# A change to a kernel

A Trainium2 kernel in raw Bass. Each change is traced through the code before it is run; then its result is given, and at the end why.

## The inputs

From the reference program:

~~~python
kernel_name = 'mk_gnn_resnorm_d4_gnn_r32_61b624'
~~~

The reference program's inputs, by name, type and shape:

~~~text
x: float32 [3125, 64]
src: int32 [100000]
dst: int32 [100000]
edge_attr_64: float32 [100000, 64]
edge_type_8: int32 [100000]
L0_gnn_W_self: float32 [64, 64]
L0_gnn_b_self: float32 [64]
L0_gnn_W: float32 [8, 64, 64]
L0_gnn_att_src: float32 [8, 64]
L0_gnn_att_dst: float32 [8, 64]
L0_gnn_bias: float32 [8, 64]
L1_gnn_weight1: float32 [64, 64]
L1_gnn_weight2: float32 [64, 64]
L2_gnn_W_msg: float32 [3, 64, 64]
L2_gnn_W_self: float32 [3, 64, 64]
L2_gnn_b: float32 [3, 64]
L3_gnn_u: float32 [16, 32]
L3_gnn_W1: float32 [128, 128]
L3_gnn_b1: float32 [128]
L3_gnn_W2: float32 [128, 128]
L3_gnn_b2: float32 [128]
L3_gnn_Wa: float32 [128, 224]
L3_gnn_ba: float32 [128]
L3_gnn_Wb: float32 [64, 128]
L3_gnn_bb: float32 [64]
~~~

## The kernel

This version passes the check below. Parts that the changes do not touch are left out, as marked.

~~~python
from contextlib import ExitStack
import concourse.bass as bass
from concourse import mybir
from concourse.alu_op_type import AluOpType as ALU
ACT = mybir.ActivationFunctionType
AX = mybir.AxisListType.X
F32 = mybir.dt.float32
BF16 = mybir.dt.bfloat16
F16 = mybir.dt.float16
I32 = mybir.dt.int32
U32 = mybir.dt.uint32
P = 128
N = 3125
E = 100000
D = 64
R = 8
# ... lines 17 to 26 left out
B = 8
# ... lines 28 to 33 left out
TW = D + 2
# ... lines 35 to 45 left out
BIG = float(2.0 ** 100)
SLOPE = 0.2
EPS = 1e-5
CW = 512
DC = -(-NP // CW)
RING = 6
LONG = 4 * RING
# ... lines 53 to 58 left out
WHOLE = (NB0 - RING) // LONG
# ... lines 60 to 66 left out
assert RING + LONG * WHOLE + 4 <= NB0 and 2 * P * B <= 2048 and NB0 <= P
class Steps:
    def __init__(self, eng, sem):
        self.eng, self.sem, self.n = eng, sem, 0
# ... lines 71 to 86 left out
def edge_keys(nc, k):
    with Stage(nc) as c:
        def sb(name, shape, dt=F32):
            return c.enter_context(nc.sbuf_tensor(name, shape, dt))
        def sem(name):
            return c.semaphore(name)
# ... lines 93 to 143 left out
        score = sb("score", [P, NT, 2, R])
# ... lines 145 to 178 left out
        def _(pool):
            step = Steps(pool, const_step)
            nc.gpsimd.iota(k.iota_row[:], [[1, P]], base=0, channel_multiplier=0,
# ... lines 182 to 184 left out
            nc.gpsimd.iota(k.iota_low[:], [[1, P]], base=0, channel_multiplier=0,
# ... lines 186 to 233 left out
        def _(dve):
# ... lines 235 to 248 left out
            v.tensor_tensor(high_hot[:], high[:].unsqueeze(2).to_broadcast([P, 784, 16]),
                            k.iota_row[:, 0:16].unsqueeze(1).to_broadcast([P, 784, 16]),
                            ALU.is_equal).then_inc(hot_ready, 1)
            v.tensor_tensor(low_hot[:], low[:].unsqueeze(2).to_broadcast([P, 784, 16]),
                            k.iota_row[:, 0:16].unsqueeze(1).to_broadcast([P, 784, 16]),
                            ALU.is_equal).then_inc(hot_ready, 1)
# ... lines 255 to 301 left out
            for i, (counts, w) in enumerate(((cnt, GW), (cnt3, GW // 8))):
# ... lines 303 to 321 left out
                if i == 0:
                    step(v.tensor_scalar(scrap[:], ends[:], 0.0, float(SLOTS), ALU.is_equal, ALU.mult))
# ... lines 324 to 346 left out
        def _(act):
# ... lines 348 to 350 left out
            for t in range(NT):
# ... lines 352 to 355 left out
                nc.scalar.copy(rows[:, t % 4, :, D + 1:TW], s_ps[:, t % 2, 0:R].unsqueeze(2)).then_inc(row_ready, 1)
                nc.scalar.copy(score[:, t], s_ps[:, t % 2, 0:2 * R].rearrange("p (w r) -> p w r", w=2)).then_inc(row_ready, 1)
# ... lines 358 to 360 left out
            for w in range(2):
                act.dma_start(k.score_row[w].rearrange("(t p r) -> p t r", p=P, r=R),
                              score[:, :, w, :]).then_inc(score_written, 16)
# ... lines 364 to 398 left out
def node_tables(nc, k):
    with Stage(nc) as c:
        def sb(name, shape, dt=F32):
            return c.enter_context(nc.sbuf_tensor(name, shape, dt))
        def sem(name):
            return c.semaphore(name)
# ... lines 405 to 446 left out
        def _(dve):
# ... lines 448 to 457 left out
            for a in range(2):
                step(v.tensor_scalar(visit_hot[:, a, :], group_b[0:100, :], hundred[0:100, a:a + 1], None, ALU.is_equal))
# ... lines 460 to 462 left out
            step(v.tensor_scalar(fresh, fresh, -BIG, None, ALU.mult))
# ... lines 464 to 470 left out
            step(v.tensor_tensor(k.pre[:], k.pre[:], bias_sum[:].unsqueeze(1).to_broadcast([P, NT, D]), ALU.add))
# ... lines 472 to 480 left out
def group_records(nc, k):
    with Stage(nc) as c:
        def sb(name, shape, dt=F32):
            return c.enter_context(nc.sbuf_tensor(f"gr_{name}", shape, dt))
        def sem(name):
            return c.semaphore(f"gr_{name}")
# ... lines 487 to 496 left out
        before = c.enter_context(nc.psum_tensor("gr_before", [P, CW], F32))
# ... lines 498 to 552 left out
        def _(dve):
# ... lines 554 to 556 left out
            def body(j, first):
                ch.wait()
                v.tensor_tensor(hot[:], k.group_f[:, bass.ds(j, 1)].to_broadcast([P, GW]), iota_group[:],
                                ALU.is_equal).then_inc(hot_ready, 1)
                dve.wait_ge(counted, j + 1)
                ch.step(v.tensor_tensor(places[:], before[:, 0:GW], next_place[:], ALU.add))
                ch(v.scalar_tensor_tensor(scrap[:], places[:], 1.0, hot[:], ALU.mult, ALU.mult, accum_out=place[:]))
                ch.step(v.tensor_tensor(next_place[:], column[:, 0:GW], next_place[:], ALU.add))
                if not first:
                    dve.wait_ge(placed, j * 32)
                v.tensor_copy(place_i[:], place[:]).then_inc(place_ready, 1)
            with dve.If(disorder(mybir.EngineType.DVE) > 0):
                v.tensor_copy(next_place[:], k.starts[:]).then_inc(step_sem, 1)
                dve.wait_ge(masks_ready, 3)
                ch.begin(1)
                body(0, True)
                with dve.Fori(1, EC) as j:
                    ch.begin(j * steps + 1)
                    body(j, False)
            with dve.Else():
                dve.sem_inc(skipped, 1)
class Chain:
    def __init__(self, eng, sem):
        self.eng, self.sem, self.base, self.n = eng, sem, 0, 0
    def begin(self, base):
        self.base, self.n = base, 0
    def __call__(self, ins):
        self.n += 1
        ins.then_inc(self.sem, 1)
    def wait(self, back=0):
        self.eng.wait_ge(self.sem, self.base + (self.n - back))
    def step(self, ins):
        self(ins)
        self.wait()
class Turn:
    def __init__(self, o, it=None):
        self.o, self.it = o, it
    def __call__(self, per, more=0):
        return self.o * per + more if self.it is None else self.it * (LONG * per) + (self.o * per + more)
    def round(self, d):
        r = (self.o + d) // RING
        return r if self.it is None else self.it * (LONG // RING) + r
    def pairs(self, d):
        r = (self.o + d) // 2
        return r if self.it is None else self.it * (LONG // 2) + r
    def has(self, d):
        return self.it is not None or 0 <= self.o + d < NB0
    def after(self, d):
        return self.o >= d
def turns(eng, first, step):
    for o in range(first, RING):
        step(Turn(o))
    with eng.Fori(0, WHOLE) as it:
        for o in range(LONG):
            step(Turn(RING + o, it))
    for o in range(RING + LONG * WHOLE, NB0 + 2):
        step(Turn(o))
def attention(nc, k):
    with Stage(nc) as c:
        def sb(name, shape, dt=F32):
            return c.enter_context(nc.sbuf_tensor(f"at_{name}", shape, dt))
        def ps(name, shape, dt=F32):
            return c.enter_context(nc.psum_tensor(name, shape, dt))
        def sem(name):
            return c.semaphore(f"at_{name}")
        rec = sb("rec_s", [P, RING, B, MW])
        hs = sb("hs", [P, RING, B, TW])
        key = sb("key", [P, 2, 2, B])
        miss = sb("miss", [P, 2, B, P])
        far = sb("far", [P, 2, B, P])
        low_hot = sb("src_low_hot", [P, 2, B, P], F16)
        pair_hot = sb("pair_hot", [P, 2, B, SW], F16)
        count = sb("count_s", [P, 2, B + 1, SW], F16)
        hit = sb("hit", [P, 2, B, P])
        hit_t = sb("hit_t", [P, 2, B, P], BF16)
        run = sb("run", [P, 2, B, 2])
        lrelu = sb("lrelu", [P, 2, B, 2])
        best_rest = sb("best_rest", [P, 2, B])
        pick = sb("pick", [P, 2, 6, B], BF16)
        drawn = sb("drawn", [P, 2, B, 2])
        fade_in = sb("fade_in", [P, 2, B])
# ... lines 638 to 649 stand in the diff
        parts_step = sem("parts_step")
        hot_ready, far_ready, masked_ready, top_ready = (sem("hot_ready"), sem("far_ready"), sem("masked_ready"),
                                                            sem("top_ready"))
        hit_ready, hit_t_ready, fade_asked, fade_ready = (sem("hit_ready"), sem("hit_t_ready"), sem("fade_asked"),
                                                          sem("fade_ready"))
        pick_ready, picked_ready, zed_taken, weight_asked = (sem("pick_ready"), sem("picked_ready"), sem("zed_taken"),
                                                             sem("weight_asked"))
        weight_ready, hw_ready, sums_ready, acc_step = (sem("weight_ready"), sem("hw_ready"), sem("sums_ready"),
                                                        sem("acc_step"))
        near_ready, count_ready, count_written = (sem("near_ready"), sem("count_ready"),
# ... lines 660 to 665 stand in the diff
        A_LOOP = LONG // RING
        PARTS = WHOLE * A_LOOP
        @block.sync
        def _(sp):
            def load(n, d):
                s = (n.o + d) % RING
                _, offs = nc.values_load_multi_w_load_instructions(
                    k.att_row[0:1, 0, bass.ds(n(B, d * B), B)], engines=[mybir.EngineType.SP],
                    min_val=0, max_val=EP, skip_runtime_bounds_check_because="clamped to the table's end")
                if n.after(RING - d):
                    sp.wait_ge(gathered[s], n.round(d) * (16 * B))
                    sp.sem_inc(passed, 1)
                    sp.wait_ge(hot_ready, n(1, d + 1 - RING))
                for u in range(B):
                    sp.dma_start(rec[:, s, u, :], k.meta[bass.ds(offs[u], P), :]).then_inc(rec_loaded[s], 16)
            def records(part, rows):
                to = nc.values_load_multi_w_load_instructions(
                    k.aside_i[0:1, 0:1], engines=[mybir.EngineType.SP], min_val=0, max_val=EP + P,
                    skip_runtime_bounds_check_because="0 or EP + P")[1][0]
                sp.dma_start(k.attr[bass.ds(to + part * CR, rows), :].rearrange("(p r) f -> p (r f)", p=P),
                             k.edge_attr[bass.ds(part * CR, rows), :].rearrange("(p r) f -> p (r f)", p=P)
                             ).then_inc(rec_written, 16)
            def step(n):
                if n.has(4):
                    load(n, 4)
                if n.it is not None and n.o % RING == 0:
                    records(n.it * A_LOOP + (n.o // RING - 1), CR)
            for o in range(4):
                load(Turn(o), 0)
            sp.dma_start(k.acc[:], k.table[0:(NG + 1) * P, :].rearrange("(g k) f -> k g f", k=P)).then_inc(acc_loaded, 16)
            turns(sp, 0, step)
            records(PARTS, EP + P - PARTS * CR)
            sp.wait_ge(rec_written, 16 * (PARTS + 1))
            for s in range(2):
                sp.wait_ge(count_written[s], 16 * (NB0 // 2))
        @block.gpsimd
        def _(pool):
            def step(n):
                if not n.has(0):
                    return
                s = n.o % RING
                pool.wait_ge(rec_loaded[s], (n.round(0) + 1) * (16 * B))
                if n.after(RING):
                    pool.wait_ge(hw_ready, n(1, 1 - RING))
                pool.sem_inc(passed, 1)
                for u in range(B):
                    if n.after(LEAD):
                        pool.wait_ge(near_ready, n(B, u + 1 - LEAD * B))
                        pool.sem_inc(passed, 1)
                    pool.indirect_dma_start(hs[:, s, u, :], None, k.table,
                                            bass.IndirectOffsetOnAxis(rec[:, s, u, 0:1].bitcast(U32), 0)
                                            ).then_inc(gathered[s], 16)
            nc.gpsimd.iota(iota_high[:], [[1, NT]], base=0, channel_multiplier=0,
                           allow_small_or_imprecise_dtypes=True).then_inc(iota_ready, 1)
            turns(pool, 0, step)
        @block.scalar
        def _(act):
            a = nc.scalar
            def turned(n, d, h):
                s, half = (n.o + d) % 2, slice(4 * h, 4 * h + 4)
                act.wait_ge(masked_ready, n(2, 2 * d + h + 1))
                if h == 0:
                    if n.after(2 - d):
                        act.wait_ge(picked_ready, n(1, d - 1))
                    a.copy(pick[:, s, 0:3], k.dst_parts[:, :, bass.ds(n(B, d * B), B)]).then_inc(dst_copied, 1)
                a.activation(hit_t[:, s, half], masked[:, half], ACT.Identity, bias=k.ones_f[:, 0:1],
                             scale=1.0 / BIG).then_inc(hit_t_ready, 1)
            def hits(n, h):
                s, half = n.o % 2, slice(4 * h, 4 * h + 4)
                if h == 0:
                    act.wait_ge(far_ready, n(1, 1))
                    if n.after(2):
                        act.wait_ge(sums_ready, n(1, -1))
                a.activation(hit[:, s, half], far[:, s, half], ACT.Identity, bias=k.ones_f[:, 0:1],
                             scale=1.0 / BIG).then_inc(hit_ready, 1)
            def keep(n, d, i):
                if i == 0 and n.after(2 - d):
                    act.wait_ge(count_written[(n.o + d) % 2], n.pairs(d) * 16)
                act.wait_ge(near_ready, n(B, d * B + i + 1))
                a.copy(count[:, (n.o + d) % 2, i, 0:AW], near[:, (n.o + d) % 2, 0:AW]).then_inc(count_ready, 1)
# ... lines 746 to 749 left out
            def step(n):
                if n.has(1):
                    keep(n, 1, 0)
                    keep(n, 1, 1)
                if n.has(-1):
                    act.wait_ge(weight_asked, n(1))
                    a.activation(weight[:, (n.o + 1) % 2], lz[:, (n.o + 1) % 2], ACT.Exp).then_inc(weight_ready, 1)
                if n.has(1):
                    keep(n, 1, 2)
                if n.has(0):
                    hits(n, 0)
                if n.has(1):
                    keep(n, 1, 3)
                if n.has(0):
                    act.wait_ge(fade_asked, n(1, 1))
                    a.activation(fade[:, n.o % 3], fade_in[:, n.o % 2], ACT.Exp).then_inc(fade_ready, 1)
                if n.has(1):
                    keep(n, 1, 4)
                if n.has(0):
                    hits(n, 1)
                if n.has(1):
# ... lines 771 to 778 left out
        def _(pe):
            def scores(n, d, h):
# ... lines 781 to 784 left out
                for u in range(4 * h, 4 * h + 4):
                    t = pe.transpose(masked[:, u, :], far[:, (n.o + d) % 2, u, :], k.ident[:])
# ... lines 787 to 793 left out
                    if n.after(1):
                        pe.wait_ge(zed_taken, n(1))
                for u in range(4 * h, 4 * h + 4):
                    m = pe.matmul(picked[:, 6 * u:6 * u + 6], hit_t[:, s, u, :], pick[:, s, :, u], start=True, stop=True)
                if h == 1:
                    m.then_inc(picked_ready, 1)
            def gather_sums(n, d, h):
                s = (n.o + d) % 2
                if h == 0:
                    pe.wait_ge(hw_ready, n(1, d + 1))
                    pe.wait_ge(hit_ready, n(2, 2 * d + 2))
                    if n.after(1 - d):
                        pe.wait_ge(acc_step, n(B, d * B))
                for u in range(4 * h, 4 * h + 4):
                    m = pe.matmul(sums[:, u // 4, (u % 4) * TW:(u % 4 + 1) * TW], hit[:, s, u, :], hw[:, s, u, :],
                                  start=True, stop=True)
                if h == 1:
                    m.then_inc(sums_ready, 1)
            def carries(n, d):
                s, past = (n.o + d) % 2, (n.o + d + 1) % 2
                _, at = nc.values_load_multi_w_load_instructions(
                    k.start_row[0:1, bass.ds(n(1, d), 1), 0:2].rearrange("a p c -> a (p c)"),
                    engines=[mybir.EngineType.PE], min_val=0, max_val=B,
                    skip_runtime_bounds_check_because="a visit of a batch, or the zeros behind it")
                if n.after(1 - d):
                    pe.wait_ge(count_ready, n(B, d * B))
                    if n.after(2 - d):
                        pe.wait_ge(deg_added, n(1, d - 1))
                else:
                    pe.wait_ge(run_start, 4)
                for i in range(2):
                    pe.matmul(near[:, s, 0:SW], k.carry_by[:, i, :],
                              count[:, past, bass.ds(at[i], 1), :].rearrange("p i c -> p (i c)"), start=(i == 0), stop=False)
            def counts(n, d, i):
                s = (n.o + d) % 2
                if i:
                    pe.wait_ge(count_ready, n(B, d * B + i))
                pe.matmul(near[:, s, 0:SW], low_hot[:, s, i, :], pair_hot[:, s, i, :], start=False,
                          stop=True, skip_group_check=(i > 0)).then_inc(near_ready, 1)
            def step(n):
                if n.has(1):
                    carries(n, 1)
                    pe.wait_ge(hot_ready, n(1, 2))
                    counts(n, 1, 0)
                if n.has(-2):
                    gather_sums(n, -2, 0)
                if n.has(1):
                    counts(n, 1, 1)
                if n.has(-2):
                    gather_sums(n, -2, 1)
                if n.has(1):
                    counts(n, 1, 2)
                    scores(n, 1, 0)
                    counts(n, 1, 3)
                    scores(n, 1, 1)
                    counts(n, 1, 4)
                if n.has(0):
                    picks(n, 0)
                if n.has(1):
                    counts(n, 1, 5)
                if n.has(0):
                    picks(n, 1)
                if n.has(1):
                    counts(n, 1, 6)
                    counts(n, 1, 7)
            turns(pe, -1, step)
        @block.vector
        def _(dve):
            v = nc.vector
            def pairs(n, d, u):
                return v.tensor_scalar(pair_hot[:, (n.o + d) % 2, u, 0:AW], k.iota_wide[:],
                                       rec[:, (n.o + d) % RING, u, 1:2], None, ALU.is_equal)
            def update(groups, n, d, u):
                a = k.acc[:, bass.ds(groups[u], 1), :].rearrange("p g f -> p (g f)")
                if n.after(1 - d) or u:
                    dve.wait_ge(acc_step, n(B, d * B + u))
                v.scalar_tensor_tensor(a, a, fade[:, (n.o + d) % 3, u:u + 1],
                                       sums[:, u // 4, (u % 4) * TW:(u % 4 + 1) * TW], ALU.mult, ALU.add
                                       ).then_inc(acc_step, 1)
            def step(n):
# ... lines 874 to 890 stand in the diff
                    v.tensor_reduce(drawn[:, w], picked[:, 0:6 * B].rearrange("p (u w i) -> p u w i", w=2, i=3), AX,
                                    ALU.add).then_inc(zed_taken, 1)
                if here:
                    dve.wait_ge(top_ready, n(1, 1))
                    v.tensor_tensor_scan(run[:, s].rearrange("p u i -> p (u i)"),
                                         k.fresh[:, vis, :].rearrange("p u i -> p (u i)"),
                                         k.self_top[:, vis, :].rearrange("p u i -> p (u i)"), run[:, w, B - 1, 1:2],
                                         ALU.add, ALU.max).then_inc(best_step, 1)
                if back:
                    dve.wait_ge(zed_taken, n(1))
                    v.tensor_tensor(zed[:, w], hs[:, (n.o - 1) % RING, :, D + 1], drawn[:, w, :, 0], ALU.add).then_inc(zed_step, 1)
                if here:
                    dve.wait_ge(best_step, n(2, 1))
                    v.tensor_tensor(lrelu[:, s], run[:, s], k.dst_v[:, vis].unsqueeze(2).to_broadcast([P, B, 2]),
                                    ALU.add).then_inc(best_step, 1)
                if back:
                    dve.wait_ge(zed_step, n(3, -2))
                    v.scalar_tensor_tensor(zed[:, w], zed[:, w], SLOPE, zed[:, w], ALU.mult, ALU.max).then_inc(zed_step, 1)
                if here:
                    dve.wait_ge(best_step, n(2, 2))
                    v.scalar_tensor_tensor(lrelu[:, s], lrelu[:, s], SLOPE, lrelu[:, s], ALU.mult,
                                           ALU.max).then_inc(parts_step, 1)
                if back:
                    dve.wait_ge(zed_step, n(3, -1))
                    v.tensor_tensor(zed[:, w], zed[:, w], drawn[:, w, :, 1], ALU.subtract).then_inc(zed_step, 1)
                if here:
                    dve.wait_ge(parts_step, n(4, 1))
                    v.tensor_copy(pick[:, s, 3], lrelu[:, s, :, 1]).then_inc(parts_step, 1)
                if back:
                    dve.wait_ge(zed_step, n(3))
                    v.tensor_scalar(lz[:, w], zed[:, w], 0.0, None, ALU.min).then_inc(weight_asked, 1)
                if here:
                    v.tensor_tensor(fade_in[:, s], lrelu[:, s, :, 0], lrelu[:, s, :, 1], ALU.subtract).then_inc(fade_asked, 1)
                    dve.wait_ge(parts_step, n(4, 2))
                    v.tensor_tensor(best_rest[:, s], lrelu[:, s, :, 1], pick[:, s, 3], ALU.subtract).then_inc(parts_step, 1)
                if next2:
                    m, q = n.o % 2, (n.o + 2) % RING
                    dve.wait_ge(rec_loaded[q], (n.round(2) + 1) * (16 * B))
                    if n.after(0):
                        dve.wait_ge(near_ready, n(B, B))
                    v.scalar_tensor_tensor(key[:, m], k.group_v[:, bass.ds(n(B, 2 * B), B)].unsqueeze(1).to_broadcast([P, 2, B]), -float(P),
                                           rec[:, q, :, 4:6].rearrange("p u c -> p c u"), ALU.mult, ALU.add).then_inc(key_step, 1)
                if here:
                    dve.wait_ge(parts_step, n(4, 3))
# ... lines 935 to 941 stand in the diff
                    v.tensor_tensor(pick[:, s, 5], best_rest[:, s], pick[:, s, 4], ALU.subtract).then_inc(pick_ready, 1)
                if next2:
# ... lines 944 to 950 stand in the diff
                if past:
                    groups = nc.values_load_multi_w_load_instructions(
                        k.att_row[0:1, 1, bass.ds(n(B, -2 * B), B)], engines=[mybir.EngineType.DVE],
                        min_val=0, max_val=NG, skip_runtime_bounds_check_because="clamped to the spare group")[1]
                    dve.wait_ge(sums_ready, n(1, -1))
                    dve.wait_ge(fade_ready, n(1, -1))
                for u in range(B):
                    if past:
                        update(groups, n, -2, u)
                    if next2:
                        ins = pairs(n, 2, u)
                        if u == B - 1:
                            ins.then_inc(hot_ready, 1)
                    if back and u == 3:
                        dve.wait_ge(weight_ready, n(1))
                        v.tensor_tensor(hw[:, w], hs[:, (n.o - 1) % RING],
                                        weight[:, w].unsqueeze(2).to_broadcast([P, B, TW]), ALU.mult).then_inc(hw_ready, 1)
            v.memset(k.zero_f[:], 0.0).then_inc(run_start, 1)
            v.memset(run[:, 1, B - 1, 1:2], -BIG).then_inc(run_start, 1)
            v.memset(count[:, :, B, :], 0.0).then_inc(run_start, 1)
            v.memset(count[:, :, 0:B, AW:SW], 0.0).then_inc(run_start, 1)
# ... lines 972 to 977 stand in the diff
            dve.wait_ge(deg_added, NB0)
def finish_attention(nc, k):
    with Stage(nc) as c:
        def sb(name, shape, dt=F32):
            return c.enter_context(nc.sbuf_tensor(name, shape, dt))
        def sem(name):
            return c.semaphore(name)
        inv = sb("inv", [P, NG - 1])
        by_group = sb("by_group", [GN, NT, 8, D])
        summed = sb("att_summed", [P, NT, D])
        group_ps = c.enter_context(nc.psum_tensor("group_ps", [P, 3, CW], F32))
        total_ps = c.enter_context(nc.psum_tensor("total_ps", [P, CW], F32))
        total = sb("src_total", [P, NT])
        units_i = sb("src_units_i", [P, NT], I32)
        unit_end = sb("src_unit_end", [P, NT])
        none = sb("src_none", [P, NT])
        total_ready = sem("src_total_ready")
        fin_step, scaled = sem("fin_step"), sem("fin_scaled")
        group_ready, group_copied, cleared = sem("group_ready"), sem("group_copied"), sem("by_group_cleared")
        moved = [sem("moved0"), sem("moved1")]
        block = c.enter_context(nc.Block())
        groups = NG - 1
        per = 8
        halves = ((0, 13), (13, NT))
        @block.sync
        def _(sp):
            sp.wait_ge(cleared, 1)
            for i, (a, b) in enumerate(halves):
                sp.wait_ge(group_copied, b)
                for j in range(8 if i == 0 else 4):
                    sp.dma_start(summed[j * GN:(j + 1) * GN, a:b, :], by_group[:, a:b, j, :]).then_inc(moved[i], 16)
        @block.vector
        def _(dve):
            v = nc.vector
            step = Steps(dve, fin_step)
            v.memset(by_group[:, NT - 1], 0.0).then_inc(cleared, 1)
            step(v.reciprocal(inv[:], k.acc[:, 0:groups, D]))
            for t in range(NT):
                a, b = t * per, min(t * per + per, groups)
                v.tensor_tensor(k.acc[:, a:b, 0:D], k.acc[:, a:b, 0:D],
                                inv[:, a:b].unsqueeze(2).to_broadcast([P, b - a, D]), ALU.mult).then_inc(scaled, 1)
            dve.wait_ge(total_ready, 1)
            step(v.memset(none[:], 0.0))
            step(v.tensor_scalar(total[:], total_ps[:, 0:NT], float(UNIT - 1), None, ALU.add))
            step(v.tensor_copy(units_i[:], total[:]))
            step(v.tensor_single_scalar(units_i[:], units_i[:], 9, ALU.arith_shift_right))
            step(v.tensor_copy(k.units[:], units_i[:]))
            step(v.tensor_tensor_scan(unit_end[:], k.units[:], none[:], 0.0, ALU.add, ALU.add))
            step(v.tensor_tensor(k.row_base[:], unit_end[:], k.units[:], ALU.subtract))
            step(v.tensor_scalar(k.row_base[:], k.row_base[:], float(UNIT), -1.0, ALU.mult, ALU.add))
            step(v.tensor_scalar(total[:], unit_end[:], -1.0, 0.0, ALU.add, ALU.max))
            step(v.tensor_scalar(total[:], total[:], float(UNIT), None, ALU.mult))
            step(v.tensor_copy(k.last_row[:], total[0:1, :]))
            step(v.tensor_scalar(k.last_unit[:], unit_end[:, NT - 1:NT], -1.0, None, ALU.add))
            for i in range(2):
                step(v.tensor_scalar(k.iota_p2[:, i:i + 1], k.iota_p[:], float(P * i), None, ALU.add))
            for i, (a, b) in enumerate(halves):
                dve.wait_ge(moved[i], 16 * 8)
                step(v.tensor_tensor(k.pre[:, a:b], k.pre[:, a:b], summed[:, a:b], ALU.add))
        @block.tensor
        def _(pe):
            pe.matmul(total_ps[:, 0:NT], k.ones_f[:], k.out_deg[:], start=True, stop=True).then_inc(total_ready, 1)
            for t in range(NT):
                pe.wait_ge(scaled, t + 1)
                if t >= 3:
                    pe.wait_ge(group_copied, t - 2)
                a, b = t * per, min(t * per + per, groups)
                pe.matmul(group_ps[0:GN, t % 3, 0:(b - a) * D], k.relations[:], k.acc[:, a:b, 0:D], start=True,
                          stop=True).then_inc(group_ready, 1)
        @block.scalar
        def _(act):
            act.wait_ge(cleared, 1)
            for t in range(NT):
                act.wait_ge(group_ready, t + 1)
                w = min(per, groups - t * per)
                nc.scalar.copy(by_group[:, t, 0:w, :], group_ps[0:GN, t % 3, 0:w * D].rearrange("p (j d) -> p j d", d=D)
                               ).then_inc(group_copied, 1)
            a, b = halves[1]
            act.wait_ge(group_copied, b)
            for j in range(4, 8):
                act.dma_start(summed[j * GN:(j + 1) * GN, a:b, :], by_group[:, a:b, j, :]).then_inc(moved[1], 16)
def layernorm(nc, k, name, x_t=None, ahead=()):
    with Stage(nc) as c:
        def sb(n, shape, dt=F32):
            return c.enter_context(nc.sbuf_tensor(f"{name}_{n}", shape, dt))
        def sem(n):
            return c.semaphore(f"{name}_{n}")
# ... lines 1065 to 1075 left out
        def _(dve):
# ... lines 1077 to 1081 left out
            step(v.tensor_tensor(k.pre[:], k.pre[:], mean[:].unsqueeze(2).to_broadcast(wide), ALU.subtract))
# ... lines 1083 to 1086 left out
            for i, (a, b) in enumerate(halves):
                v.tensor_tensor(k.x_n[:, a:b, :], k.pre[:, a:b, :], std[:, a:b].unsqueeze(2).to_broadcast([P, b - a, D]),
# ... lines 1089 to 1131 left out
def neighbour_sum(nc, k, layer, order):
# ... lines 1133 to 1136 left out
    with Stage(nc) as c:
        def sb(n, shape, dt=F32):
            return c.enter_context(nc.sbuf_tensor(f"{name}_{n}", shape, dt))
        def sem(n):
            return c.semaphore(f"{name}_{n}")
# ... lines 1142 to 1173 left out
        def _(sp):
# ... lines 1175 to 1179 left out
            def more(i, first):
# ... lines 1181 to 1185 left out
                sp.dma_start(extra[:].unsqueeze(1), k.slots[:, bass.ds(at, 1), 0:AW]).then_inc(extra_loaded, 16)
# ... lines 1187 to 1267 left out
        def _(dve):
# ... lines 1269 to 1271 left out
            if degree:
# ... lines 1273 to 1279 left out
                step(v.tensor_tensor(k.feat[:], k.x_n[:], root[:].unsqueeze(2).to_broadcast([P, NT, D]), ALU.mult))
# ... lines 1281 to 1292 left out
            def without_past(i, q):
                n, rows = groups_of_chunk(q), M if degree else P
                now, g = sums_of(i, q), q * CG
                by = lambda a, b: k.minus_past[0:rows, g + a:g + b].unsqueeze(2).to_broadcast([rows, b - a, GN])
# ... lines 1297 to 1308 left out
                if i and order[i - 1] == q + 1:
# ... lines 1310 to 1312 left out
                    v.tensor_tensor(past_edge[0:rows].unsqueeze(1), grouped(now[:, CW - GN:CW]), by(CG, CG + 1), ALU.mult
# ... lines 1314 to 1369 left out
def degree_layer(nc, k):
    with Stage(nc) as c:
        def sb(n, shape, dt=F32):
            return c.enter_context(nc.sbuf_tensor(f"deg_{n}", shape, dt))
        def sem(n):
            return c.semaphore(f"deg_{n}")
# ... lines 1376 to 1421 left out
        def _(dve):
# ... lines 1423 to 1435 left out
            for b in range(4):
                t0, t1 = 7 * b, min(7 * b + 7, NT)
                part = turned[:, b, 0:(t1 - t0) * M].rearrange("p (t m) -> p t m", m=M)
                step(v.tensor_tensor(k.pre[:, t0:t1, :], part[:, :, 0:D],
                                     root[:, t0:t1].unsqueeze(2).to_broadcast([P, t1 - t0, D]), ALU.mult))
                step(v.tensor_tensor(k.pre[:, t0:t1, :], k.pre[:, t0:t1, :], k.x_n[:, t0:t1, :], ALU.add))
def message_layers(nc, k, orders):
    with Stage(nc) as c:
        def sb(n, shape, dt=F32):
            return c.enter_context(nc.sbuf_tensor(f"msg_{n}", shape, dt))
        def sem(n):
            return c.semaphore(f"msg_{n}")
# ... lines 1448 to 1488 left out
        def _(pool):
# ... lines 1490 to 1492 left out
            clear = k.zero_b[:].bitcast(F32)[:, 0:192].unsqueeze(1).to_broadcast([P, 3, 192])
# ... lines 1494 to 1498 left out
        def _(sp):
# ... lines 1500 to 1504 left out
            def more(l, i, first):
# ... lines 1506 to 1510 left out
                sp.dma_start(extra[:].unsqueeze(1), k.slots[:, bass.ds(at, 1), 0:AW]).then_inc(extra_loaded, 16)
# ... lines 1512 to 1635 left out
        def _(dve):
# ... lines 1637 to 1642 left out
            def by(q, a, b):
                return k.minus_past[:, q * CG + a:q * CG + b].unsqueeze(2).to_broadcast([P, b - a, GN])
# ... lines 1645 to 1647 left out
            def without_past(l, i):
# ... lines 1649 to 1665 left out
                if above:
                    counted(v.tensor_tensor(past_edge[:].unsqueeze(1), grouped(now[:, CW - GN:CW]), by(q + 1, 0, 1), ALU.mult))
# ... lines 1668 to 1729 left out
def edge_tables(nc, k):
    with Stage(nc) as c:
        def sb(n, shape, dt=F32):
            return c.enter_context(nc.sbuf_tensor(f"et_{n}", shape, dt))
        def sem(n):
            return c.semaphore(f"et_{n}")
# ... lines 1736 to 1746 left out
        ps = c.enter_context(nc.psum_tensor("et_ps", [P, 7, CW], F32))
# ... lines 1748 to 1770 left out
        def _(pe):
            def turn(q):
# ... lines 1773 to 1775 left out
                for t in range(t0, t1):
                    m = pe.transpose(ps[0:D, q, (t % 4) * P:(t % 4 + 1) * P], k.x_n[:, t, :], k.ident[:])
                m.then_inc(turned, 1)
            def product(q):
# ... lines 1780 to 1783 left out
                for t in range(t0, t1):
                    m = pe.matmul(ps[:, q, (t % 4) * H:(t % 4 + 1) * H], k.x_t[:, t * P:(t + 1) * P], w1a[:], start=True,
# ... lines 1786 to 1793 left out
        def _(act):
            a = nc.scalar
            def columns(q):
                act.wait_ge(turned, q + 1)
                a.copy(k.x_t[:, q * CW:q * CW + cols[q]], ps[0:D, q, 0:cols[q]]).then_inc(x_copied, 1)
            def first(q):
                t0, t1 = tiles(q)
                act.wait_ge(y_ready, q + 1)
                a.copy(k.y[:, t0:t1, 0], ps[:, q, 0:(t1 - t0) * H].rearrange("p (t h) -> p t h", h=H)).then_inc(first_copied, 1)
# ... lines 1803 to 1817 left out
        def _(dve):
# ... lines 1819 to 1823 left out
            step(v.tensor_tensor(k.pre[:], k.pre[:], mean[:].unsqueeze(2).to_broadcast(wide), ALU.subtract))
# ... lines 1825 to 1828 left out
            for t0, t1 in groups:
                v.tensor_tensor(k.x_n[:, t0:t1, :], k.pre[:, t0:t1, :],
                                std[:, t0:t1].unsqueeze(2).to_broadcast([P, t1 - t0, D]), ALU.mult).then_inc(normed, 1)
# ... lines 1832 to 1841 left out
            def remainder(q):
                t0, t1 = tiles(q)
                dve.wait_ge(first_copied, q + 1)
                v.tensor_tensor(rest[:, q % 2, 0:t1 - t0], ps[:, q, 0:(t1 - t0) * H].rearrange("p (t h) -> p t h", h=H),
# ... lines 1846 to 1869 left out
def edge_loop(nc, k):
    with Stage(nc) as c:
        def sb(n, shape, dt=F32):
            return c.enter_context(nc.sbuf_tensor(f"el_{n}", shape, dt))
        def ps(n, shape, dt=F32):
            return c.enter_context(nc.psum_tensor(f"el_{n}", shape, dt))
        def sem(n):
            return c.semaphore(f"el_{n}")
# ... lines 1878 to 1880 left out
        miss = sb("miss", [P, 2, B, P], BF16)
# ... lines 1882 to 1899 left out
        miss_t = ps("miss_t", [P, B, P], BF16)
        ea_ps = ps("ea_ps", [P, CW])
        h1_ps = ps("h1_ps", [P, CW])
        h2_ps = ps("h2_ps", [P, 2, CW])
        rank_ps = ps("rank_ps", [P, 2, NT])
        quad_rows = sb("quad_rows", [P, LOADS, 4, HR])
        quad_hot = sb("quad_hot", [P, 4, 4, P])
        sum_ps = ps("sum_ps", [P, 2, CW])
# ... lines 1908 to 1993 left out
        def _(pe):
            def turn_ends(it, o, start):
# ... lines 1996 to 1999 left out
                for u in range(B):
                    t = pe.transpose(miss_t[:, u, :], miss[:, s, u, :], k.ident_b[:])
# ... lines 2002 to 2084 left out
        def _(act):
# ... lines 2086 to 2104 left out
            def relu2(it, o, h, start):
# ... lines 2106 to 2109 left out
                a.copy(rows[:, j, :, H:H + 1], src_low[:, o % RECS, 4 * h:4 * h + 4].unsqueeze(2)).then_inc(rows_ready, 1)
# ... lines 2111 to 2151 left out
        def _(dve):
            v = nc.vector
            ch = Chain(dve, step_sem)
            def ends_of(it, o, start):
# ... lines 2156 to 2163 left out
                v.tensor_tensor(miss[:, s], near[:, s].unsqueeze(2).to_broadcast([P, B, P]),
                                k.iota_row[:].unsqueeze(1).to_broadcast([P, B, P]), ALU.not_equal).then_inc(miss_ready, 1)
# ... lines 2166 to 2173 left out
                ch.step(v.tensor_tensor(hot[:, s], tile_mark[:, s].unsqueeze(1).to_broadcast([P, NT, B]),
                                        k.iota_tile[:].unsqueeze(2).to_broadcast([P, NT, B]), ALU.is_equal))
# ... lines 2176 to 2180 left out
            def places_of(it, o, first):
# ... lines 2182 to 2186 left out
                ch.step(v.tensor_tensor(upto[:, s], upto[:, s], first_place[:, s].unsqueeze(2).to_broadcast([P, NT, B]), ALU.add))
                ch.step(v.tensor_tensor(upto[:, s], upto[:, s], hot[:, s], ALU.mult))
                ch(v.tensor_reduce(place[:, s], upto[:, s].rearrange("p t u -> p u t"), AX, ALU.add))
                ch.step(v.scalar_tensor_tensor(aside[:, s], valid[:, s], 0.0, k.junk[:, s * B:s * B + B], ALU.is_equal,
# ... lines 2191 to 2196 left out
            def table():
# ... lines 2198 to 2221 left out
                step(v.tensor_tensor(found[:, :, 1], found[:, :, 1], k.last_unit[:].to_broadcast([P, 3]), ALU.min))
# ... lines 2223 to 2225 left out
            def quad_hots(it, some):
                for i in some:
# ... lines 2228 to 2230 left out
                    v.tensor_tensor(quad_hot[:, i % 4], quad_rows[:, i % LOADS, :, H:H + 1].to_broadcast([P, 4, P]),
                                    k.iota_row[:].unsqueeze(1).to_broadcast([P, 4, P]), ALU.is_equal).then_inc(quad_hot_ready, 1)
# ... lines 2233 to 2282 left out
def tile_sums(nc, k):
    with Stage(nc) as c:
        def sb(n, shape, dt=F32):
            return c.enter_context(nc.sbuf_tensor(f"ts_{n}", shape, dt))
        def sem(n):
            return c.semaphore(f"ts_{n}")
# ... lines 2289 to 2340 left out
        def _(dve):
            v = nc.vector
            def hots(it, o, first):
# ... lines 2344 to 2346 left out
                v.tensor_tensor(hot[:, o % 4], rows[:, o % LOADS, :, H:H + 1].to_broadcast([P, 4, P]),
                                k.iota_row[:].unsqueeze(1).to_broadcast([P, 4, P]), ALU.is_equal).then_inc(hot_ready, 1)
# ... lines 2349 to 2371 left out
def node_update(nc, k, out):
    with Stage(nc) as c:
        def sb(n, shape, dt=F32):
            return c.enter_context(nc.sbuf_tensor(f"nu_{n}", shape, dt))
        def sem(n):
            return c.semaphore(f"nu_{n}")
# ... lines 2378 to 2389 left out
        ps = c.enter_context(nc.psum_tensor("nu_ps", [P, 7, CW], F32))
# ... lines 2391 to 2413 left out
        def _(pe):
            def turn(g):
                pe.wait_ge(mean_ready, g + 1)
                for q in chunks(g):
                    for t in range(4 * q, min(4 * q + 4, NT)):
                        m = pe.transpose(ps[:, q, (t % 4) * P:(t % 4 + 1) * P], k.sums[:, t, :], k.ident[:])
                    m.then_inc(turned, 1)
            def hidden(g):
                for q in chunks(g):
                    pe.wait_ge(mean_copied, q + 1)
                    pe.matmul(ps[:, q, 0:cols[q]], wa_x[:], k.x_t[:, q * CW:q * CW + cols[q]], start=True, stop=False)
                    pe.matmul(ps[:, q, 0:cols[q]], wa_m[:], mean_t[:, q * CW:q * CW + cols[q]], start=False,
                              stop=True).then_inc(z_ready, 1)
            def outer(g):
                for q in chunks(g):
                    pe.wait_ge(z_done, q + 1)
                    pe.matmul(ps[0:D, q, 0:cols[q]], wb[:], z[:, q * CW:q * CW + cols[q]], start=True,
                              stop=True).then_inc(o_ready, 1)
            def turn_back(g):
                for q in chunks(g):
                    pe.wait_ge(o_done, q + 1)
                    for t in range(4 * q, min(4 * q + 4, NT)):
                        m = pe.transpose(ps[:, q, (t % 4) * D:(t % 4 + 1) * D], o_t[:, t * P:(t + 1) * P], k.ident[0:D, 0:D])
# ... lines 2437 to 2452 left out
        def _(act):
            def means(g):
                for q in chunks(g):
                    act.wait_ge(turned, q + 1)
                    nc.scalar.copy(mean_t[:, q * CW:q * CW + cols[q]], ps[:, q, 0:cols[q]]).then_inc(mean_copied, 1)
            def relu(g):
                for q in chunks(g):
                    act.wait_ge(z_ready, q + 1)
                    nc.scalar.activation(z[:, q * CW:q * CW + cols[q]], ps[:, q, 0:cols[q]], ACT.Relu,
                                         bias=ba_u[:, 0:1]).then_inc(z_done, 1)
            def outputs(g):
                for q in chunks(g):
                    act.wait_ge(o_ready, q + 1)
                    nc.scalar.activation(o_t[:, q * CW:q * CW + cols[q]], ps[0:D, q, 0:cols[q]], ACT.Identity,
# ... lines 2467 to 2487 left out
        def _(dve):
# ... lines 2489 to 2492 left out
            def means(g):
                t0, t1 = T[g]
                v.tensor_tensor(k.sums[:, t0:t1], k.sums[:, t0:t1],
                                share[:, t0:t1].unsqueeze(2).to_broadcast([P, t1 - t0, H]), ALU.mult).then_inc(mean_ready, 1)
            def centre(g):
                t0, t1 = T[g]
                for q in chunks(g):
                    a, b = 4 * q, min(4 * q + 4, NT)
                    dve.wait_ge(back, q + 1)
                    v.tensor_tensor(k.pre[:, a:b, :], k.x_n[:, a:b, :],
                                    ps[:, q, 0:(b - a) * D].rearrange("p (t m) -> p t m", m=D), ALU.add).then_inc(pre_done, 1)
# ... lines 2504 to 2507 left out
                step(v.tensor_tensor(pre, pre, mean[:, t0:t1].unsqueeze(2).to_broadcast(wide), ALU.subtract))
                step(v.tensor_tensor(square[:, t0:t1], pre, pre, ALU.mult))
                v.tensor_reduce(var[:, t0:t1], square[:, t0:t1], AX, ALU.add).then_inc(var_ready, 1)
            def norm(g):
# ... lines 2512 to 2514 left out
                v.tensor_tensor(k.x_n[:, t0:t1, :], k.pre[:, t0:t1, :],
                                std[:, t0:t1].unsqueeze(2).to_broadcast([P, t1 - t0, D]), ALU.mult).then_inc(normed, 1)
# ... lines 2517 to 2530 left out
def gnn_stack_kernel(nc, x_rows, x_cols, src, dst, edge_type, edge_attr, w_cat, w_t, att_src, att_dst,
# ... lines 2532 to 2554 left out
    with ExitStack() as c:
        def sb(name, shape, dt=F32):
            return c.enter_context(nc.sbuf_tensor(name, shape, dt))
        c.enter_context(nc.allow_non_contiguous_dma(reason="tables of a few thousand words, laid out once"))
        k.iota_row = sb("iota_row", [P, P])
        k.iota_p = sb("iota_p", [P, 1])
        k.visit_col = sb("visit_col", [P, B])
        k.iota_low = sb("iota_low", [P, P], F16)
# ... lines 2563 to 2685 left out
~~~

## The check

Each version is built for the chip and then run in the instruction-level simulator with its race detector on. The run must end, and the outputs must be finite and agree with the reference within bounds. A version can fail by a data race, a semaphore race, a deadlock, NaN or inf, wrong values, a read of memory that it has not written, or a refusal by the build. The simulator fills memory that was never written with NaN and refuses most reads of bytes that still belong to an earlier tile. The race detector takes semaphore waits and drains, with what follows from them, as order. Queue order serves between TensorE's matmuls and transposes, except in the row-tile case below; on another engine it does not order a compute instruction's write after an earlier compute instruction's read, whatever the distance. It also counts as data races, when nothing orders them, two engines on one PSUM bank and 32-partition quadrant, reads included; two matmuls from different row tiles of one tiling mode into one bank and quadrant; and two Pool instructions in which different Q7 cores both read or both write the same 16 partitions, the cores being counted from each operand's start partition. A wait on an engine's compute instruction covers its earlier compute instructions. Most reads of SBUF or PSUM bytes last written under another tensor's name are refused, padding included.

## Change 1, to the kernel above

~~~diff
--- before.py
+++ after.py
@@ -638,12 +638,14 @@
         fade = sb("fade", [P, 3, B])
         zed = sb("zed", [P, 2, B])
         lz = sb("lz", [P, 2, B])
-        weight = sb("weight", [P, 2, B])
         hw = sb("hw", [P, 2, B, TW])
         masked = ps("masked", [P, B, P])
         picked = ps("picked", [P, CW])
         sums = ps("sums_ps", [P, 2, CW])
         near = ps("near_ps", [P, 2, CW])
+        iota_ps = ps("iota_ps", [P, P])
+        weight = ps("weight_ps", [P, 2, B])
+        score = ps("score_ps", [P, 2, B])
         rec_loaded = [sem(f"rec_loaded{s}") for s in range(RING)]
         gathered = [sem(f"gathered{s}") for s in range(RING)]
         best_step, zed_step, key_step = sem("best_step"), sem("zed_step"), sem("key_step")
@@ -660,6 +662,7 @@
                                                   [sem("count_written0"), sem("count_written1")])
         deg_added, dst_copied = sem("deg_added"), sem("dst_copied")
         iota_ready, run_start, passed = sem("iota_ready"), sem("run_start"), sem("passed")
+        iota_copied, score_copied = sem("iota_copied"), sem("score_copied")
         acc_loaded, rec_written = sem("acc_loaded"), sem("records_written")
         iota_high = sb("iota_high", [P, NT])
         block = c.enter_context(nc.Block())
@@ -874,17 +877,20 @@
                 here, back, next2, past = n.has(0), n.has(-1), n.has(2), n.has(-2)
                 s, w = n.o % 2, (n.o + 1) % 2
                 vis = bass.ds(n(B), B) if here else None
+                if n.has(1):
+                    q = (n.o + 1) % RING
+                    dve.wait_ge(gathered[q], (n.round(1) + 1) * (16 * B))
+                    v.tensor_copy(score[:, w], hs[:, q, :, D + 1]).then_inc(score_copied, 1)
                 if here:
                     dve.wait_ge(masked_ready, n(2, 2))
                     dve.wait_ge(hit_t_ready, n(2, 2))
                     v.tensor_reduce(k.self_top[:, vis, 1], masked[:], AX, ALU.max).then_inc(top_ready, 1)
                 if n.has(1):
-                    q = (n.o + 1) % RING
-                    dve.wait_ge(gathered[q], (n.round(1) + 1) * (16 * B))
                     dve.wait_ge(key_step, n(2, 4))
+                    dve.wait_ge(score_copied, n(1, 2))
                     if n.after(1):
                         dve.wait_ge(hit_ready, n(2))
-                    v.scalar_tensor_tensor(far[:, w], miss[:, w], -BIG, hs[:, q, :, D + 1:D + 2].to_broadcast([P, B, P]),
+                    v.scalar_tensor_tensor(far[:, w], miss[:, w], -BIG, score[:, w].unsqueeze(2).to_broadcast([P, B, P]),
                                            ALU.mult, ALU.add).then_inc(far_ready, 1)
                 if back:
                     dve.wait_ge(picked_ready, n(1))
@@ -935,7 +941,7 @@
                     v.tensor_copy(pick[:, s, 4], best_rest[:, s]).then_inc(parts_step, 1)
                 if next2:
                     dve.wait_ge(key_step, n(2, 5))
-                    v.tensor_tensor(miss[:, m], key[:, m, 0].unsqueeze(2).to_broadcast([P, B, P]), k.iota_row[:].unsqueeze(1).to_broadcast([P, B, P]),
+                    v.tensor_tensor(miss[:, m], key[:, m, 0].unsqueeze(2).to_broadcast([P, B, P]), iota_ps[:].unsqueeze(1).to_broadcast([P, B, P]),
                                     ALU.not_equal).then_inc(key_step, 1)
                 if here:
                     dve.wait_ge(parts_step, n(4, 4))
@@ -944,7 +950,7 @@
                     v.tensor_tensor(pair_hot[:, m, :, AW:SW], rec[:, q, :, 6].unsqueeze(2).to_broadcast([P, B, NT]),
                                     iota_high[:].unsqueeze(1).to_broadcast([P, B, NT]), ALU.is_equal)
                     v.tensor_tensor(low_hot[:, m], key[:, m, 1].unsqueeze(2).to_broadcast([P, B, P]),
-                                    k.iota_low[:].unsqueeze(1).to_broadcast([P, B, P]), ALU.is_equal)
+                                    iota_ps[:].unsqueeze(1).to_broadcast([P, B, P]), ALU.is_equal)
                 if here:
                     dve.wait_ge(count_ready, n(B, B))
                     v.tensor_tensor(k.out_deg[:], k.out_deg[:], near[:, s, AW:SW], ALU.add).then_inc(deg_added, 1)
@@ -972,6 +978,8 @@
             v.memset(k.out_deg[:], 0.0).then_inc(run_start, 1)
             dve.wait_ge(run_start, 5)
             dve.wait_ge(iota_ready, 1)
+            v.tensor_copy(iota_ps[:], k.iota_row[:]).then_inc(iota_copied, 1)
+            dve.wait_ge(iota_copied, 1)
             dve.wait_ge(acc_loaded, 16)
             turns(dve, -2, step)
             dve.wait_ge(acc_step, NB0 * B)
~~~

### Trace

1. The diff, hunk by hunk.
- Declarations: `weight` leaves SBUF (2·8·4 = 64 B a partition). New PSUM tensors are `iota_ps` [P,128] F32 (512 B), `weight_ps` [P,2,8] (64 B) and `score_ps` [P,2,8] (64 B).
- Semaphores: `iota_copied` and `score_copied` are added.
- DVE `step`: the wait on `gathered[q]` moves to the top, followed by a copy of column D+1 of `hs` into `score[:, w]`. `far` reads `score` in place of `hs`.
- `miss` reads `iota_ps` in place of `k.iota_row`.
- `low_hot` reads `iota_ps` (F32) in place of `k.iota_low` (F16).
- Prologue: copy `k.iota_row` to `iota_ps`, then wait on `iota_copied`.

2. Semaphore values. Turns run from o = -2. `n.has(1)` is first true at o = -1, where `score_copied` goes to 1 and the wait is n(1, 2) = -1+2 = 1. At o = 0 the copy makes 2 and the wait is 2. In the dynamic loop n(1, 2) = it·24 + o + 2, one more per trip. At o = NB0-2, the last with `has(1)`, the wait is NB0 and NB0 copies were made. Only DVE increments it. These counts close.

3. Does the moved `gathered` wait still guard what it must? For o = -1, q = 0 and `n.round(1)` = 0, so the wait is 16·8 = 128. It stands earlier in the same turn, so it still covers the `hs` read and also the later `far`. Could its earlier place create a cycle? The gather of batch o+1 waits `rec_loaded`, `hw_ready` at n'(1, 1-RING) with n' = o+1, that is o+2-6 = o-4, and `near_ready` of a batch LEAD back. LEAD is in an omitted part. Between the old and new places DVE issued only the `self_top` reduce, whose `top_ready` is awaited by DVE in printed lines. The printed gather waits do not use it, so the move adds no cycle visible here.

4. Is `score[:, w]` overwritten before its reader ends? The copy at turn o writes slot (o+1)%2, read by `far` of turn o-2. On DVE queue order does not order a write after an earlier read. However `far` increments `far_ready`; ACT's `hits` waits for it and increments `hit_ready`. PE also waits for `far` on the `scores` path, whose opening lines are omitted, and then `masked_ready` follows. In turn o-1 DVE executes the wait `masked_ready >= n(2, 2)` for batch o-1, the very batch whose `far` was made in turn o-2. The transposes of that batch read `far`, so this covers that read. The slot is closed by that line.

5. Operands. `far` has `miss` in SBUF and `score` in PSUM. `miss` has `key` in SBUF and `iota_ps` in PSUM. `low_hot` has `key` in SBUF and `iota_ps` in PSUM. `hw` has `hs` in SBUF and `weight` in PSUM. VectorE may take one tensor input from PSUM, so each is within that rule. All three PSUM tensors are written as F32, a legal 4-byte write. ACT writing `weight` to PSUM is legal.

6. Values. `score` holds F32 copies of F32 scores. `iota_ps` holds 0..127, and `low_hot` compares whole numbers to them, so the change of dtype alters nothing. `iota_ps` is written before `turns`, with a wait on its own semaphore. `weight` is written by Exp before `hw` waits on `weight_ready >= n(1)`.

7. PSUM space. `masked` is 8·128·4 = 4096 B, 2 banks. `picked` is 512·4 = 2048 B, 1 bank. `sums` and `near` are 2 banks each. The old total is 7 banks, 14336 B. One bank of eight is left for three new tensors. In plain bytes 14336 + 512 + 64 + 64 = 14976 of 16384 fits. At one bank for each tensor the total is 7 + 3 = 10 banks, more than eight.

8. Which allocation do the printed lines support? In `edge_loop` the order is `miss_t` 2048 B, `ea_ps` 1 bank, `h1_ps` 1, `h2_ps` 2, then `rank_ps` [P,2,NT] of 2·25·4 = 200 B, then `sum_ps` [P,2,CW]. Byte packing would start `sum_ps` 200 B into a bank, shared with `rank_ps`, and would let a 512-column half cross banks. Whole-bank allocation gives 1+1+1+2+1+2 = 8 banks, exactly full. That speaks for rounding each PSUM tensor to a bank. Against it, `picked` and `total_ps` are declared at full width though few columns are used. The raw allocator's rounding is not shown outright.

9. If instead all three small tensors shared bank 7, would that be safe? After `lz` increments `weight_asked`, ACT may run `a.activation(weight[:, (n.o + 1) % 2], ...)`, a write to bank 7. DVE meanwhile goes on to `miss`, which reads `iota_ps` in the same bank and the same quadrants. DVE's wait on `weight_ready` comes only at u == 3, after `miss` and `low_hot`. Nothing between them names `weight_ready`. At o = 1, Exp of batch 0 and `miss` of batch 3 may therefore overlap. The Trainium skill's PSUM page has any two engines on one bank and quadrant colliding, at different addresses too. So sharing the bank gives a data race, with the columns disjoint.

10. Weighing. Both allocations lead to a failure. With a bank for each tensor, ten banks are asked of eight and the build refuses before any run. With packing, the ACT write of `weight` collides with DVE's reads of `iota_ps`. The `edge_loop` layout favours whole-bank rounding, and a build refusal is met first. The forecast is a refusal for lack of PSUM space, with the bank conflict as the main alternative.

Verdict before the run: the build refuses it (chance of passing: 4 in 100).

### Result

The version was refused by the build.

~~~text
AssertionError: ran out of PSUM while allocating tensor weight_ps (dt.float32[128, 2, 8])
  line 2692, in kernel: gnn_stack_kernel(nc, *args)
  line 2623, in gnn_stack_kernel: attention(nc, k)
  line 647, in attention: weight = ps("weight_ps", [P, 2, B])
  line 619, in ps: return c.enter_context(nc.psum_tensor(name, shape, dt))
~~~

## Trying a fix

Step 7 found it: seven banks were taken, `iota_ps` took the eighth, and `weight_ps` (`dt.float32[128, 2, 8]`) found none; `score_ps` would be next. Sharing needs one tensor that only DVE touches, because of step 9's ACT write, so DVE must copy `weight` in from SBUF.

~~~diff
--- before.py
+++ after.py
@@ -639,4 +639,5 @@
         zed = sb("zed", [P, 2, B])
         lz = sb("lz", [P, 2, B])
+        weight = sb("weight", [P, 2, B])
         hw = sb("hw", [P, 2, B, TW])
         masked = ps("masked", [P, B, P])
@@ -644,7 +645,7 @@
         sums = ps("sums_ps", [P, 2, CW])
         near = ps("near_ps", [P, 2, CW])
-        iota_ps = ps("iota_ps", [P, P])
-        weight = ps("weight_ps", [P, 2, B])
-        score = ps("score_ps", [P, 2, B])
+        iota_ps = ps("iota_ps", [P, P + 4 * B])
+        def cell(i):
+            return iota_ps[:, P + i * B:P + (i + 1) * B]
         rec_loaded = [sem(f"rec_loaded{s}") for s in range(RING)]
         gathered = [sem(f"gathered{s}") for s in range(RING)]
@@ -663,5 +664,5 @@
         deg_added, dst_copied = sem("deg_added"), sem("dst_copied")
         iota_ready, run_start, passed = sem("iota_ready"), sem("run_start"), sem("passed")
-        iota_copied, score_copied = sem("iota_copied"), sem("score_copied")
+        iota_copied, score_copied, weight_copied = sem("iota_copied"), sem("score_copied"), sem("weight_copied")
         acc_loaded, rec_written = sem("acc_loaded"), sem("records_written")
         iota_high = sb("iota_high", [P, NT])
@@ -881,5 +882,5 @@
                     q = (n.o + 1) % RING
                     dve.wait_ge(gathered[q], (n.round(1) + 1) * (16 * B))
-                    v.tensor_copy(score[:, w], hs[:, q, :, D + 1]).then_inc(score_copied, 1)
+                    v.tensor_copy(cell(w), hs[:, q, :, D + 1]).then_inc(score_copied, 1)
                 if here:
                     dve.wait_ge(masked_ready, n(2, 2))
@@ -891,5 +892,5 @@
                     if n.after(1):
                         dve.wait_ge(hit_ready, n(2))
-                    v.scalar_tensor_tensor(far[:, w], miss[:, w], -BIG, score[:, w].unsqueeze(2).to_broadcast([P, B, P]),
+                    v.scalar_tensor_tensor(far[:, w], miss[:, w], -BIG, cell(w).unsqueeze(2).to_broadcast([P, B, P]),
                                            ALU.mult, ALU.add).then_inc(far_ready, 1)
                 if back:
@@ -942,5 +943,5 @@
                 if next2:
                     dve.wait_ge(key_step, n(2, 5))
-                    v.tensor_tensor(miss[:, m], key[:, m, 0].unsqueeze(2).to_broadcast([P, B, P]), iota_ps[:].unsqueeze(1).to_broadcast([P, B, P]),
+                    v.tensor_tensor(miss[:, m], key[:, m, 0].unsqueeze(2).to_broadcast([P, B, P]), iota_ps[:, 0:P].unsqueeze(1).to_broadcast([P, B, P]),
                                     ALU.not_equal).then_inc(key_step, 1)
                 if here:
@@ -951,5 +952,5 @@
                                     iota_high[:].unsqueeze(1).to_broadcast([P, B, NT]), ALU.is_equal)
                     v.tensor_tensor(low_hot[:, m], key[:, m, 1].unsqueeze(2).to_broadcast([P, B, P]),
-                                    iota_ps[:].unsqueeze(1).to_broadcast([P, B, P]), ALU.is_equal)
+                                    iota_ps[:, 0:P].unsqueeze(1).to_broadcast([P, B, P]), ALU.is_equal)
                 if here:
                     dve.wait_ge(count_ready, n(B, B))
@@ -970,6 +971,8 @@
                     if back and u == 3:
                         dve.wait_ge(weight_ready, n(1))
+                        v.tensor_copy(cell(2 + w), weight[:, w]).then_inc(weight_copied, 1)
+                        dve.wait_ge(weight_copied, n(1))
                         v.tensor_tensor(hw[:, w], hs[:, (n.o - 1) % RING],
-                                        weight[:, w].unsqueeze(2).to_broadcast([P, B, TW]), ALU.mult).then_inc(hw_ready, 1)
+                                        cell(2 + w).unsqueeze(2).to_broadcast([P, B, TW]), ALU.mult).then_inc(hw_ready, 1)
             v.memset(k.zero_f[:], 0.0).then_inc(run_start, 1)
             v.memset(run[:, 1, B - 1, 1:2], -BIG).then_inc(run_start, 1)
@@ -979,5 +982,5 @@
             dve.wait_ge(run_start, 5)
             dve.wait_ge(iota_ready, 1)
-            v.tensor_copy(iota_ps[:], k.iota_row[:]).then_inc(iota_copied, 1)
+            v.tensor_copy(iota_ps[:, 0:P], k.iota_row[:]).then_inc(iota_copied, 1)
             dve.wait_ge(iota_copied, 1)
             dve.wait_ge(acc_loaded, 16)
~~~

The shared tensor takes 160 words, 640 bytes, so the total is eight banks, and only DVE touches the eighth. `weight_copied` reaches `n(1)` in step with `weight_ready`. Before a weight cell is rewritten, DVE has waited on `sums_ready` for a later batch than its last reader's, which covers that `hw`. The remaining risk is the score cell, whose reuse likely rests on an omitted `far_ready` wait in `scores`, and the earlier `gathered` wait. Chance of passing: 85 in 100.

The patched version passed the check.

The run confirms that eight banks suffice and that the `weight_copied` handshake passes the race detector; the patched version was not run on a chip. The patch cures the fault. It gives up ACT's direct write of `weight` into PSUM and the 64 B of SBUF saved, and adds a DVE copy and a wait on it in each turn with `back`. The forecast's `far_ready` wait in `scores` was a guess at left-out lines, and no hunk was tested alone. The try's "needs" and "must" go too far: a bank that ACT also writes would serve if waits separated its write from DVE's accesses, and `weight` could have stayed in SBUF and been read there by `hw`, as before the change.

## Why change 1 failed

PSUM holds eight banks of 2 KiB a partition, by the Trainium skill's PSUM page. The builder gives each PSUM tensor whole banks; that rounding is inferred from the message, since plain bytes would have fitted, and it agrees with `edge_loop`, whose tensors fill exactly eight banks when rounded. Before the change, `weight` stood in SBUF and the iota rows and scores were read there, so one bank stayed free.

On a chip. The build refuses this version, so no program exists and nothing reaches a chip.

The trace in hindsight. Steps 7 and 8 decided it: seven banks used, three tensors added, and whole-bank rounding read from `edge_loop`. Step 8 rested on an inference about the allocator, and the result supports it: 64 B were refused while 1536 B of plain bytes remained after `iota_ps`. Step 2 has the right formula and counts, but "one more per trip" is wrong: `it·24 + o + 2` grows by one per turn and by 24 per trip of the dynamic loop. Step 9's packed layout therefore never arises. Its conflict between the ACT write of `weight` and DVE's reads of `iota_ps` was not run; the patched version does not have it, because ACT writes `weight` in SBUF and DVE copies it into the shared tensor. Step 3 left LEAD to omitted lines, and step 4 the opening of `scores`; the patched version keeps the moved wait and the score copy, and the simulator found no fault in either.

To carry over. When a change moves small buffers into PSUM in a raw kernel, count whole 2 KiB banks for each tensor rather than bytes. If they are merged into one bank to fit, check for each 32-partition quadrant of that bank that a single engine touches it or that waits separate the engines.
